# A change to a kernel

A Trainium2 kernel in raw Bass. Each change is traced through the code before it is run; then its result is given, and at the end why.

## The inputs

From the reference program:

~~~python
kernel_name = 'mk_seq_preln_d1_jaxref_r4_d991a8'
_drawn_inputs = setup_inputs
def setup_inputs(seed: int=0):
    np.random.seed(seed)
    _w = jnp.asarray
    def _L0_attn_setup():
        import jax, jax.numpy as jnp
        import numpy as np
        D_MODEL = 256
        N_HEADS = 16
        D_K = D_MODEL // N_HEADS
        THETA = 10000.0
        def _rope(x, pos):
            half = D_K // 2
            inv_freq = THETA ** (-jnp.arange(0, half, dtype=jnp.float32) * 2.0 / D_K)
            ang = pos[:, None].astype(jnp.float32) * inv_freq[None, :]
            cos, sin = (jnp.cos(ang), jnp.sin(ang))
            x1, x2 = (x[..., 0::2], x[..., 1::2])
            r1 = x1 * cos - x2 * sin
            r2 = x1 * sin + x2 * cos
            out = jnp.stack([r1, r2], axis=-1).reshape(x.shape)
            return out
        key = jax.random.key(seed)
        ks = jax.random.split(key, 5)
        b, s = (4, 512)
        sc = 1.0 / np.sqrt(D_MODEL)
        return {'x': jax.random.normal(ks[0], (b, s, D_MODEL), dtype=jnp.float32), 'Wq': jax.random.normal(ks[1], (D_MODEL, D_MODEL), dtype=jnp.float32) * sc, 'Wk': jax.random.normal(ks[2], (D_MODEL, D_MODEL), dtype=jnp.float32) * sc, 'Wv': jax.random.normal(ks[3], (D_MODEL, D_MODEL), dtype=jnp.float32) * sc, 'Wo': jax.random.normal(ks[4], (D_MODEL, D_MODEL), dtype=jnp.float32) * sc}
    _L0_attn_in = _L0_attn_setup()
    def _L0_ffn_setup():
        import jax, jax.numpy as jnp
        import numpy as np
        INT8_MAX = 127.0
        def _absmax_scale(x, axes):
            amax = jnp.max(jnp.abs(x), axis=axes, keepdims=True)
            return jnp.maximum(amax, 1e-12) / INT8_MAX
        key = jax.random.key(seed)
        k1, k2 = jax.random.split(key)
        lhs = jax.random.normal(k1, (4, 2048, 256), dtype=jnp.float32)
        rhs = jax.random.normal(k2, (256, 256), dtype=jnp.float32)
        return {'lhs': lhs, 'rhs': rhs}
    _L0_ffn_in = _L0_ffn_setup()
    _d = {'L0_attn_x': _L0_attn_in['x'], 'L0_attn_Wq': _L0_attn_in['Wq'], 'L0_attn_Wk': _L0_attn_in['Wk'], 'L0_attn_Wv': _L0_attn_in['Wv'], 'L0_attn_Wo': _L0_attn_in['Wo'], 'L0_ffn_rhs': _L0_ffn_in['rhs']}
    _x0 = _d['L0_attn_x']
    _d['L0_attn_x'] = jax.random.normal(jax.random.fold_in(jax.random.key(seed), 1), (8, 1024, 256), dtype=_x0.dtype)
    del _x0
    return _d
def setup_inputs(seed=0):
    import zlib
    import numpy as np
    out = dict(_drawn_inputs(seed))
    spreads = {}
    factors = {}
    for name, (base, spread) in spreads.items():
        noise = np.random.default_rng([zlib.crc32(name.encode()), seed]).standard_normal(out[name].shape)
        drawn = base * np.exp(spread * noise) if base else spread * noise
        out[name] = jnp.asarray(drawn.astype(out[name].dtype))
    for name, factor in factors.items():
        out[name] = (out[name] * factor).astype(out[name].dtype)
    return out
~~~

## The kernel

This version passes the check below. Parts that the changes do not touch are left out, as marked.

~~~python
from contextlib import ExitStack
import numpy as np
import concourse.bass as bass
from concourse import mybir
F32 = mybir.dt.float32
BF16 = mybir.dt.bfloat16
ALU = mybir.AluOpType
ACT = mybir.ActivationFunctionType
AX = mybir.AxisListType
RMAX = bass.bass_isa.ReduceOp.max
P = 128
B, S, D = 8, 1024, 256
HEADS, DK = 16, 16
KH = D // P
SB = S // P
GH = 4
GROUPS = HEADS // GH
HH = P // DK
STACK = 6 * DK
BANK = 512
CHUNKS = S // BANK
EPS = 1e-5
MAGIC = 1.5 * 2.0 ** 23
NEG = -1e38
# ... lines 25 to 33 stand in the diff
DIAGONAL = [n for n, (c, kb) in enumerate(COMBOS) if span(c, kb)[2]]
def max_fills():
    out = []
    for qb in range(SB):
# ... lines 38 to 53 stand in the diff
        return g + 2, range(first, first + FILLS_AT[ci])
    first = EARLY + sum(FILLS_AT[:ci])
    return g + 1, range(first, first + FILLS_AT[ci])
# ... lines 57 to 68 stand in the diff
VECTOR_SIDE = {
# ... lines 70 to 80 stand in the diff
PROLOGUE = [("xt", n) for n in range(4)] + [("qk", n) for n in range(8)] + [("v", n) for n in range(4)]
class Body:
    def __init__(self, b, tail, ahead, used_before):
        self.b, self.tail, self.ahead, self.used_before = b, tail, ahead, used_before
    def side(self, g, ci):
        for kind, n in SIDE.get((g, ci), []):
            if kind in OF_NEXT and not self.ahead or kind in OF_LAST and not self.tail:
                continue
            if kind == "mx" and g == GROUPS - 1 and not self.ahead:
                continue
            yield kind, n
    def order(self):
        return [(g, kind, n) for g in range(GROUPS) for ci in range(NC) for kind, n in self.side(g, ci)]
    def use(self, g, kind, n):
        return self.used_before + self.order().index((g, kind, n))
# ... lines 96 to 101 left out
END_USES = LAST.used_before + len(LAST.order())
def middle(b):
    return Body(b, True, True, PROLOGUE_USES + len(FIRST.order()) + (b - 1) * MID_USES)
def attention_quantised_kernel(nc, x, wqT, wkT, wvT, woT, rhs, cosT, sinT, out):
# ... lines 106 to 108 left out
    q_scratch = nc.dram_tensor("q_scratch", [B, 3, D, S], BF16, kind="Internal").ap()
    k_scratch = nc.dram_tensor("k_scratch", [B, 3, D, S], BF16, kind="Internal").ap()
# ... lines 111 to 113 left out
    with ExitStack() as ctx:
        def sb(name, shape, dt):
            return ctx.enter_context(nc.sbuf_tensor(name, shape, dt))
        def psum(name, shape, dt):
            return ctx.enter_context(nc.psum_tensor(name, shape, dt))
        def sem(name):
            return ctx.enter_context(nc.semaphore(name))
# ... lines 121 to 129 stand in the diff
        ident_b = sb("ident_b", [P, P], BF16)
        mask = sb("mask", [P, GH, P], BF16)
        minus_half = sb("minus_half", [P, SB], F32)
        xt = sb("xt", [P, SB, D], F32)
# ... lines 134 to 138 left out
        raw = [sb(f"raw_{z}", [P, S], F32) for z in "qk"]
        swapped = [sb(f"swapped_{z}", [P, S], F32) for z in "qk"]
        rotated = sb("rotated", [P, BANK], F32)
        parts = [sb(f"parts_{z}", [P, 3, S], BF16) for z in "qk"]
        v_all = sb("v_all", [P, SB, D], F32)
        stack = [[sb(f"stack_{z}{g}", [P, GH, S], BF16) for g in range(GROUPS)] for z in "qk"]
        v_unit = [sb(f"v_unit{n}", [P, SB, GH, 2 * DK], F32) for n in range(2)]
        probs = [sb(f"probs{n}", [P, GH, BANK], F32) for n in range(2)]
        maxima = sb("maxima", [P, 2, SB, GH], F32)
        neg_max = sb("neg_max", [P, SB, GH], F32)
        neg_max_parts = sb("neg_max_parts", [P, SB, GH, 2], BF16)
        max_rows = sb("max_rows", [2 * GH, S], BF16)
# ... lines 151 to 153 left out
        sums = sb("sums", [HH * SB, P], F32)
        recips = sb("recips", [P, S], F32)
        res = sb("res", [P, SB, D], F32)
        stats2 = sb("stats2", [P, 2, 6], F32)
        mean_var2 = sb("mean_var2", [P, 2, 2], F32)
        var_eps2 = sb("var_eps2", [P, 2], F32)
        rstd2 = sb("rstd2", [P, 2], F32)
        xn2 = sb("xn2", [P, 2, D], F32)
# ... lines 162 to 172 stand in the diff
        weights_loaded = sem("weights_loaded")
        tables_loaded = sem("tables_loaded")
        consts_f = sem("consts_f")
        consts_ready = sem("consts_ready")
# ... lines 177 to 191 left out
        max_taken = sem("max_taken")
        neg_max_step = sem("neg_max_step")
        max_rows_placed = sem("max_rows_placed")
        scores_ready = sem("scores_ready")
        exp_done = sem("exp_done")
        diagonal_masked = sem("diagonal_masked")
        values_added = sem("values_added")
# ... lines 199 to 211 left out
        def positive(value):
            return not isinstance(value, int) or value > 0
        block = ctx.enter_context(nc.Block())
        @block.sync
        def _(sp):
            def load_x(n):
                sp.dma_start(xt[:, :, :], x_v[n]).then_inc(x_loaded, 16)
# ... lines 219 to 226 left out
            def load_stack(n, g):
# ... lines 228 to 230 left out
                if positive(GROUPS * (n - 1) + g + 1):
                    sp.wait_ge(scores_ready, STEPS * (GROUPS * (n - 1) + g + 1))
# ... lines 233 to 238 left out
                for i in range(GH):
                    sp.dma_start(stack[0][g][STACK:STACK + 2, i, :], no_max[:, :]).then_inc(stack_loaded[g], 16)
            def move_out(b, g, body=None):
                sp.wait_ge(o_copied, 2 * (GROUPS * b + g + 1))
                sp.sem_inc(passed, 1)
                if body is not None:
                    sp.wait_ge(side_ready, body.use(1, "wo", 3) + 1)
# ... lines 246 to 251 left out
            def load_sums(b, h):
                for n in range(2):
                    sp.wait_ge(o_moved[n], 16 * (GH + 1) * (2 * b + h + 1))
                src = sum_scratch[b, HH * h:HH * (h + 1), :].rearrange("h (n s) -> (h n) s", s=P)
                sp.dma_start(sums[:, :], src).then_inc(sums_loaded, 16)
            def spread_recips(b, h):
                sp.wait_ge(sums_inverted, 2 * b + h + 1)
                dst = rec_scratch[b, HH * h:HH * (h + 1), :].rearrange("h (n s) -> (h n) s", s=P)
                sp.dma_start(dst, sums[:, :]).then_inc(recips_stored, 16)
# ... lines 261 to 268 left out
            def load_residual(n):
                if positive(64 * n):
                    sp.wait_ge(out_stored, 64 * n)
                sp.dma_start(res[:, :, :], x_v[n]).then_inc(res_loaded, 16)
            def store_out(n, j):
                sp.wait_ge(out_ready, 4 * n + j + 1)
                sp.dma_start(out_v[n, :, 2 * j:2 * j + 2, :], res[:, 2 * j:2 * j + 2, :]).then_inc(out_stored, 16)
            def run(body):
# ... lines 277 to 279 left out
                if body.tail:
# ... lines 281 to 286 left out
                    load_residual(b - 1)
                    load_stack(b, 3)
                if body.ahead:
# ... lines 290 to 300 stand in the diff
                if body.ahead:
                    store_parts(b + 1, 0, 1)
# ... lines 303 to 308 stand in the diff
                    swap_pairs(1, 0, body.emptied("qk", 5))
                    swap_pairs(1, 1, body.emptied("qk", 7))
                move_out(b, 2)
            load_x(0)
            for w, src in ((wq, wqT), (wk, wkT), (wv, wvT), (wo, woT), (rhs_f, rhs)):
# ... lines 314 to 317 left out
            for h in range(2):
                for z in range(2):
                    swap_pairs(h, z, PROLOGUE.index(("qk", 4 * h + 2 * z + 1)) + 1)
# ... lines 321 to 332 left out
            for j in range(4):
                store_out(B - 1, j)
            sp.wait_ge(out_stored, 64 * B)
            for z in range(2):
                sp.wait_ge(parts_stored[z], 32 * B)
            for n in range(2):
                sp.wait_ge(o_moved[n], 16 * (GH + 1) * 2 * B)
# ... lines 340 to 359 stand in the diff
                q0, w, diagonal = span(c, kb)
                if ci == 0:
                    pe.wait_ge(v_unit_ready, u + 1)
# ... lines 363 to 369 stand in the diff
                    last = nc.tensor.matmul(o_bank[32 * i:32 * (i + 1), q0 - BANK * c:q0 - BANK * c + w],
                                            v_unit[g % 2][:, kb, i, :], probs[ci % 2][:, i, 0:w],
                                            start=(kb == 0), stop=(kb == 4 * c + 3), skip_group_check=True)
                last.then_inc(values_added, 1)
            def max_scores(b, g, f):
                qb, _, h0, heads, k0, kw, diagonal = FILLS[f]
# ... lines 376 to 384 stand in the diff
                for i in range(heads):
                    last = nc.tensor.matmul(bank[:, i, :], stack[0][g][:, h0 + i, P * qb:P * (qb + 1)],
                                            stack[1][g][:, h0 + i, k0:k0 + kw],
                                            start=not diagonal and i == 0, stop=True, skip_group_check=True)
                last.then_inc(max_scores_ready, 1)
            def side(kind, n, use):
                if positive(use):
                    pe.wait_ge(side_free, use)
                half = side_bank[:, :].rearrange("p (s n) -> p s n", s=2)
                if kind == "xt":
                    for s in range(2):
                        for k in range(KH):
                            last = nc.tensor.transpose(side_bank[:, P * (2 * k + s):P * (2 * k + s + 1)],
                                                       xt[:, 2 * n + s, P * k:P * (k + 1)], ident_f[:, :])
                elif kind == "qk":
                    h, z, c = n // 4, n // 2 % 2, n % 2
                    for k in range(KH):
                        last = nc.tensor.matmul(side_bank[:, :], (wq, wk)[z][:, k, P * h:P * (h + 1)],
                                                xnT[:, k, BANK * c:BANK * (c + 1)], start=(k == 0), stop=(k == KH - 1))
                elif kind == "v":
                    for s in range(2):
                        for k in range(KH):
                            last = nc.tensor.matmul(half[:, s, :], xnT[:, k, P * (2 * n + s):P * (2 * n + s + 1)],
                                                    wv[:, k, :], start=(k == 0), stop=(k == KH - 1))
                elif kind == "mx":
                    for t in range(4):
                        lhs = neg_max_parts[:, 4 * n + t, :, :].rearrange("p h a -> p (h a)")
                        last = nc.tensor.matmul(side_bank[0:2 * GH, P * t:P * (t + 1)], lhs, ident_b[:, :],
                                                start=True, stop=True)
                elif kind == "wo":
                    for s in range(2):
                        for k in range(KH):
                            last = nc.tensor.matmul(half[:, s, :], attn[:, k, P * (2 * n + s):P * (2 * n + s + 1)],
                                                    wo[:, k, :], start=(k == 0), stop=(k == KH - 1))
# ... lines 419 to 425 stand in the diff
                        for k in range(KH):
                            last = nc.tensor.matmul(half[:, s, :], quantT[:, s, k, :], rhs_8[:, k, :],
                                                    start=(k == 0), stop=(k == KH - 1))
                last.then_inc(side_ready, 1)
            def side_wait(kind, n, element, unit):
                if kind == "xt":
                    pe.wait_ge(xn_ready, SB * element + 2 * n + 2)
                elif kind == "mx":
                    pe.wait_ge(neg_max_step, 3 * unit + 3)
                elif kind == "wo":
                    pe.wait_ge(attn_scaled, 2 * (element + 1))
                elif kind == "tq":
                    pe.wait_ge(tail_step, 13 * (4 * element + n + 1))
            def run(body):
                b = body.b
                for g in range(GROUPS):
                    for ci in range(NC):
                        if ci + 1 < NC:
                            nxt = (b, g, ci + 1)
                        elif g + 1 < GROUPS:
                            nxt = (b, g + 1, 0)
                        else:
                            nxt = (b + 1, 0, 0) if body.ahead else None
# ... lines 449 to 470 stand in the diff
            for use, (kind, n) in enumerate(PROLOGUE):
                side_wait(kind, n, 0, 0)
                side(kind, n, use)
            for f in range(NF):
                max_scores(0, 0, f)
            for f in range(EARLY):
                max_scores(0, 1, f)
# ... lines 478 to 485 stand in the diff
            run(LAST)
            for n in range(4):
                for step, kind in enumerate(OF_LAST):
                    side_wait(kind, n, B - 1, 0)
                    side(kind, n, END_USES + 3 * n + step)
        @block.scalar
        def _(act):
# ... lines 493 to 504 stand in the diff
                if positive(NC * u + (NC if c else 4)):
                    act.wait_ge(values_added, NC * u + (NC if c else 4))
                if c == 0:
                    if positive(16 * (GH + 1) * (2 * b + g // 2)):
                        act.wait_ge(o_moved[g % 2], 16 * (GH + 1) * (2 * b + g // 2))
                nc.scalar.activation(o_raw[g % 2][:, BANK * c:BANK * (c + 1)], o_bank[:, :], ACT.Copy)\
                    .then_inc(o_copied, 1)
            def empty(kind, n, use, element, unit):
                act.wait_ge(side_ready, use + 1)
                if kind == "xt":
                    src = side_bank[:, :].rearrange("p (k n) -> p k n", k=KH)
                    nc.scalar.activation(xnT[:, :, 2 * P * n:2 * P * (n + 1)], src, ACT.Copy).then_inc(side_free, 1)
                elif kind == "qk":
                    h, z, c = n // 4, n // 2 % 2, n % 2
                    before = ROPE_HALF * (2 * element + h - 1) + 2 * ROPE_OPS * (z + 1)
                    if not (isinstance(element, int) and element == 0 and h == 0):
                        if positive(before):
                            act.wait_ge(rope_step, before)
                    nc.scalar.activation(raw[z][:, BANK * c:BANK * (c + 1)], side_bank[:, :], ACT.Copy)\
                        .then_inc(side_free, 1)
                elif kind == "v":
                    if positive(GROUPS * element):
                        act.wait_ge(v_unit_ready, GROUPS * element)
                    src = side_bank[:, :].rearrange("p (s n) -> p s n", s=2)
                    nc.scalar.activation(v_all[:, 2 * n:2 * n + 2, :], src, ACT.Copy).then_inc(side_free, 1)
                else:
                    if positive(16 * GH * unit):
                        act.wait_ge(max_rows_placed, 16 * GH * unit)
                    nc.scalar.activation(max_rows[:, BANK * n:BANK * (n + 1)], side_bank[0:2 * GH, :], ACT.Copy)\
                        .then_inc(side_free, 1)
                    if n == 1:
                        act.wait_ge(side_free, use + 1)
                        g = place_group[0]
                        for i in range(GH):
                            act.dma_start(stack[0][g][STACK:STACK + 2, i, :], max_rows[2 * i:2 * i + 2, :])\
                                .then_inc(max_rows_placed, 16)
            place_group = [0]
            def run(body):
                b = body.b
                for g in range(GROUPS):
                    for ci in range(NC):
                        exps(b, g, ci)
                        if ci == 0 and g > 0:
                            copy_o(b, g - 1, 1)
                        elif ci == 0 and body.tail:
                            copy_o(b - 1, GROUPS - 1, 1)
                        if ci == 4:
                            copy_o(b, g, 0)
                        if ci > 0:
                            for kind, n in body.side(g, ci - 1):
                                if kind in BY_SCALAR:
                                    place_group[0] = (g + 1) % GROUPS
                                    empty(kind, n, body.use(g, kind, n), b + 1, GROUPS * b + g + 1)
            for use, (kind, n) in enumerate(PROLOGUE):
                empty(kind, n, use, 0, 0)
            for n in range(2):
                empty("mx", n, len(PROLOGUE) + n, 0, 0)
            run(FIRST)
            with act.Fori(1, B - 1) as b:
# ... lines 564 to 567 left out
        def _(dve):
            def take_max(b, g, f):
                qb, part, h0, heads, _, kw, _ = FILLS[f]
                n = NF * (GROUPS * b + g) + f
                if f == 0:
# ... lines 573 to 579 stand in the diff
                u = GROUPS * b + g
                dve.wait_ge(max_taken, NF * (u + 1))
                nc.vector.tensor_reduce(neg_max[:, :, :], maxima[:, :, :, :].rearrange("p a q h -> p q h a"),
                                        AX.X, ALU.max, negate=True).then_inc(neg_max_step, 1)
                dve.wait_ge(neg_max_step, 3 * u + 1)
                if positive(16 * GH * u):
                    dve.wait_ge(max_rows_placed, 16 * GH * u)
                nc.vector.tensor_copy(neg_max_parts[:, :, :, 0], neg_max[:, :, :]).then_inc(neg_max_step, 1)
                dve.wait_ge(neg_max_step, 3 * u + 2)
                nc.vector.tensor_tensor(neg_max_parts[:, :, :, 1], neg_max[:, :, :], neg_max_parts[:, :, :, 0],
                                        ALU.subtract).then_inc(neg_max_step, 1)
            def statistics(n, k):
                if k == 0:
                    dve.wait_ge(x_loaded, 16 * (n + 1))
                    if positive(17 * n):
                        dve.wait_ge(norm_step, 17 * n)
                    if positive(SB * n):
                        dve.wait_ge(xn_ready, SB * n)
                for s in range(4 * k, 4 * k + 4):
                    nc.vector.bn_stats(stats[:, s, :], xt[:, s, :]).then_inc(norm_step, 1)
# ... lines 600 to 609 left out
            def normalise(n, k):
                dve.wait_ge(rstd_ready, n + 1)
                for s in range(4 * k, 4 * k + 4):
                    nc.vector.tensor_scalar(xt[:, s, :], xt[:, s, :], mean_var[:, s, 0:1], rstd[:, s:s + 1],
                                            ALU.subtract, ALU.mult).then_inc(xn_ready, 1)
            def invert_sums(b, h):
                dve.wait_ge(sums_loaded, 16 * (2 * b + h + 1))
                nc.vector.reciprocal(sums[:, :], sums[:, :]).then_inc(sums_inverted, 1)
            def scale_attn(b, h):
                dve.wait_ge(recips_loaded, 16 * HH * (2 * b + h + 1))
                for n in range(2):
                    dve.wait_ge(o_moved[n], 16 * (GH + 1) * (2 * b + h + 1))
                nc.vector.tensor_tensor(attn[:, h, :], attn[:, h, :], recips[:, :], ALU.mult).then_inc(attn_scaled, 1)
            half = side_bank[:, :].rearrange("p (s n) -> p s n", s=2)
            def add_attention(n, j, use):
                t = 13 * (4 * n + j)
                dve.wait_ge(side_ready, use + 1)
# ... lines 627 to 630 left out
                dve.wait_ge(side_free, use + 1)
# ... lines 632 to 641 left out
            def quantise(n, j):
                t = 13 * (4 * n + j)
                dve.wait_ge(rstd2_ready, 4 * n + j + 1)
                for s in range(2):
                    nc.vector.tensor_scalar(xn2[:, s, :], res[:, 2 * j + s, :], mean_var2[:, s, 0:1],
                                            rstd2[:, s:s + 1], ALU.subtract, ALU.mult).then_inc(tail_step, 1)
                dve.wait_ge(tail_step, t + 7)
                nc.vector.tensor_reduce(row_amax[:, :], xn2[:, :, :], AX.X, ALU.max, apply_absolute_value=True)\
                    .then_inc(tail_step, 1)
                dve.wait_ge(tail_step, t + 8)
                nc.vector.tensor_scalar(row_scale[:, j, :], row_amax[:, :], 1e-12, 1.0 / 127.0, ALU.max, ALU.mult)\
                    .then_inc(tail_step, 1)
                dve.wait_ge(tail_step, t + 9)
                nc.vector.reciprocal(row_inv[:, :], row_scale[:, j, :]).then_inc(tail_step, 1)
                dve.wait_ge(tail_step, t + 10)
                for s in range(2):
# ... lines 658 to 664 stand in the diff
                nc.vector.tensor_scalar(quantT[:, :, :, :], side_b16, -127.0, None, ALU.max).then_inc(side_free, 1)
            def finish_rows(n, j, use):
                dve.wait_ge(side_ready, use + 1)
                if positive(4 * n + j):
                    dve.wait_ge(out_ready, 4 * n + j)
                for s in range(2):
                    last = nc.vector.scalar_tensor_tensor(out=ff_out[:, s, :], in0=half[:, s, :],
                                                          scalar=row_scale[:, j, s:s + 1], in1=rhs_scale[:, :],
                                                          op0=ALU.mult, op1=ALU.mult)
                last.then_inc(side_free, 1)
                dve.wait_ge(side_free, use + 1)
                rows = res[:, 2 * j:2 * j + 2, :]
                nc.vector.tensor_tensor(rows, rows, ff_out[:, :, :], ALU.add).then_inc(out_ready, 1)
            def run(body):
                b = body.b
                for g in range(GROUPS):
                    for ci in range(NC):
                        gf, fills = fills_at(g, ci)
                        fills = list(fills) if gf < GROUPS or body.ahead else []
                        bf, gf = (b, gf) if gf < GROUPS else (b + 1, gf - GROUPS)
                        for f in fills[:2]:
                            take_max(bf, gf, f)
                        for kind, n in body.side(g, ci):
                            use = body.use(g, kind, n)
                            if kind == "wo":
                                add_attention(b - 1, n, use)
                            elif kind == "tq":
                                copy_quantT(use)
                            elif kind == "ff":
                                finish_rows(b - 1, n, use)
                        for kind, n in VECTOR_SIDE.get((g, ci), []):
# ... lines 696 to 698 left out
                                normalise(b + 1, n)
                            elif kind == "sums" and (n == 0 or body.tail):
                                invert_sums(b - n, n)
                            elif kind == "scale" and (n == 0 or body.tail):
                                scale_attn(b - n, n)
                            elif kind == "quant" and body.tail:
                                quantise(b - 1, n)
                        for f in fills[2:]:
                            take_max(bf, gf, f)
                        if ci == AHEAD - 1 and fills:
                            negate_max(bf, gf)
            nc.vector.memset(maxima[:, 1, 0:4, :], NEG).then_inc(presets_ready, 1)
            nc.vector.memset(no_max[:, :], 0.0).then_inc(presets_ready, 1)
            for g in range(GROUPS):
                nc.vector.memset(stack[0][g][STACK:P, :, :], 0.0).then_inc(presets_ready, 1)
# ... lines 714 to 731 stand in the diff
            dve.wait_ge(rhs_step, 6)
            nc.vector.tensor_scalar(rhs_8[:, :, :], rhs_f[:, :, :], 127.0, -127.0, ALU.min, ALU.max)\
                .then_inc(rhs_step, 1)
            dve.wait_ge(presets_ready, 2 + GROUPS)
            for f in range(NF):
# ... lines 737 to 746 left out
            for n in range(4):
                use = END_USES + 3 * n
                add_attention(B - 1, n, use)
                quantise(B - 1, n)
                copy_quantT(use + 1)
                finish_rows(B - 1, n, use + 2)
        @block.gpsimd
        def _(pool):
# ... lines 755 to 763 left out
            def rope(n, h, k):
# ... lines 765 to 783 left out
                elif op == 4:
                    pool.wait_ge(rope_step, t + 4)
                    args = (r, rotated[:, :], parts[z][:, 0, cols], ALU.subtract)
                elif op == 5:
                    args = (parts[z][:, 1, cols], rotated[:, :], parts[z][:, 0, cols], ALU.subtract)
                else:
                    pool.wait_ge(rope_step, t + 6)
                    args = (parts[z][:, 2, cols], r, parts[z][:, 1, cols], ALU.subtract)
                nc.gpsimd.tensor_tensor(*args).then_inc(rope_step, 1)
            def lay_out_values(b, g, emptied):
                u = GROUPS * b + g
                if emptied is not None:
                    pool.wait_ge(side_free, emptied)
                    pool.sem_inc(passed, 1)
                if positive(NC * (u - 1)):
                    pool.wait_ge(values_added, NC * (u - 1))
                pool.sem_inc(passed, 1)
                src = v_all[:, :, GH * DK * g:GH * DK * (g + 1)].rearrange("p k (h d) -> p k h d", d=DK)
# ... lines 802 to 808 stand in the diff
                                        pattern=[[0, GH], [1, P]], channel_multiplier=-1)\
                    .then_inc(diagonal_masked, 1)
            def run(body):
                b = body.b
                for g in range(GROUPS):
                    k = 0
                    for ci in range(NC):
# ... lines 816 to 823 left out
                        for kind, n in body.side(g, ci):
                            if kind == "wo":
                                power2(b - 1, n)
                        if g in ROPE_AT and body.ahead:
# ... lines 828 to 837 left out
            for g in range(GROUPS):
                nc.gpsimd.memset(stack[1][g][STACK:P, :, :], 0.0).then_inc(consts_f, 1)
            pool.wait_ge(consts_f, 6 + GROUPS)
            for g in range(GROUPS):
                nc.gpsimd.memset(stack[1][g][STACK:STACK + 2, :, :], 1.0).then_inc(consts_f, 1)
# ... lines 843 to 847 left out
            nc.gpsimd.affine_select(out=mask[:, :, :], in_=mask[:, :, :], compare_op=ALU.is_ge, fill=NEG, base=0,
                                    pattern=[[0, GH], [-1, P]], channel_multiplier=1).then_inc(consts_f, 1)
            pool.wait_ge(consts_f, 9 + 2 * GROUPS)
# ... lines 851 to 857 stand in the diff
                if h == 0:
                    lay_out_values(0, 0, len(PROLOGUE))
            run(FIRST)
            with pool.Fori(1, B - 1) as b:
# ... lines 862 to 895 left out
~~~

## The check

Each version is built for the chip and then run in the instruction-level simulator with its race detector on. The run must end, and the outputs must be finite and agree with the reference within bounds. A version can fail by a data race, a semaphore race, a deadlock, NaN or inf, wrong values, a read of memory that it has not written, or a refusal by the build. The simulator fills memory that was never written with NaN and refuses most reads of bytes that still belong to an earlier tile.

## Change 1, to the kernel above

~~~diff
--- before.py
+++ after.py
@@ -25,9 +25,11 @@
 THETA = 10000.0
 Q_PARTS = (0, 1, 2, 0, 1, 0)
 K_PARTS = (0, 0, 0, 1, 1, 2)
-COMBOS = [(c, kb) for c in range(CHUNKS) for kb in range(4 * (c + 1))]
+COMBOS = [(0, kb) for kb in range(4)] + [(1, kb) for kb in (0, 4, 1, 5, 2, 6, 3, 7)]
 NC = len(COMBOS)
-STEPS = 2 * NC
+STEPS = GH * NC
+RING = 3
+assert STEPS % RING == 0
 def span(c, kb):
     q0 = max(BANK * c, P * kb)
     return q0, BANK * (c + 1) - q0, P * kb >= BANK * c
@@ -38,16 +40,16 @@
         ranges = [(0, 0, P * (qb + 1))] if qb < 4 else [(0, 0, BANK), (1, BANK, P * (qb + 1) - BANK)]
         for part, k0, kw in ranges:
             per = min(GH, BANK // kw)
-            per = {1: 1, 2: 2, 3: 2, 4: 4}[per] if kw != 3 * P else 1
+            per = 1 if kw >= 3 * P else 2 if kw == 2 * P or qb == 0 else 4
             for h0 in range(0, GH, per):
                 out.append((qb, part, h0, per, k0, kw, k0 + kw == P * (qb + 1)))
     return out
 FILLS = max_fills()
 NF = len(FILLS)
-FILLS_AT = [4, 3, 2, 1, 4, 4, 5, 4, 4, 3, 2, 2]
+FILLS_AT = [4, 3, 2, 1, 4, 4, 5, 3, 4, 2, 5, 2]
 AHEAD = 8
 EARLY = sum(FILLS_AT[AHEAD:])
-assert sum(FILLS_AT) == NF == 38 and len(FILLS_AT) == NC
+assert sum(FILLS_AT) == NF and NF % RING == 0 and len(FILLS_AT) == NC
 def fills_at(g, ci):
     if ci >= AHEAD:
         first = sum(FILLS_AT[AHEAD:ci])
@@ -57,12 +59,11 @@
 SIDE = {
     (0, 5): [("xt", 0)], (0, 6): [("xt", 1)], (0, 7): [("xt", 2)], (0, 8): [("mx", 0), ("mx", 1)],
     (0, 9): [("xt", 3)], (0, 10): [("qk", 0)],
-    (1, 0): [("qk", 1)], (1, 1): [("qk", 2)], (1, 2): [("wo", 0)], (1, 3): [("qk", 3)],
-    (1, 4): [("tq", 0), ("wo", 1)], (1, 5): [("ff", 0)], (1, 6): [("tq", 1), ("wo", 2)],
-    (1, 7): [("ff", 1)], (1, 8): [("mx", 0), ("mx", 1), ("tq", 2)], (1, 9): [("ff", 2), ("wo", 3)],
-    (1, 11): [("tq", 3)],
-    (2, 0): [("ff", 3)], (2, 1): [("qk", 4)], (2, 4): [("qk", 5)], (2, 5): [("qk", 6)], (2, 6): [("qk", 7)],
-    (2, 8): [("mx", 0), ("mx", 1)],
+    (1, 0): [("qk", 1)], (1, 1): [("qk", 2)], (1, 2): [("wo", 0)], (1, 3): [("qk", 3)], (1, 4): [("wo", 1)],
+    (1, 5): [("tq", 0)], (1, 6): [("wo", 2)], (1, 7): [("ff", 0)], (1, 8): [("mx", 0), ("mx", 1)],
+    (1, 9): [("wo", 3)], (1, 10): [("tq", 1)], (1, 11): [("ff", 1)],
+    (2, 0): [("tq", 2)], (2, 1): [("ff", 2)], (2, 2): [("qk", 4)], (2, 3): [("tq", 3)], (2, 4): [("ff", 3)],
+    (2, 5): [("qk", 5)], (2, 6): [("qk", 6)], (2, 7): [("qk", 7)], (2, 8): [("mx", 0), ("mx", 1)],
     (3, 0): [("v", 0)], (3, 2): [("v", 1)], (3, 4): [("v", 2)], (3, 6): [("v", 3)],
     (3, 8): [("mx", 0), ("mx", 1)],
 }
@@ -70,11 +71,11 @@
     (0, 2): [("stats", 0)], (0, 3): [("stats", 1)], (0, 4): [("norm", 0), ("sums", 1)], (0, 5): [("norm", 1)],
     (0, 8): [("scale", 1)],
     (1, 3): [("quant", 0)], (1, 5): [("quant", 1)], (1, 7): [("quant", 2)], (1, 10): [("quant", 3)],
-    (2, 4): [("sums", 0)], (2, 8): [("scale", 0)],
+    (2, 5): [("sums", 0)], (2, 10): [("scale", 0)],
 }
 ROPE_OPS = 7
 ROPE_HALF = 4 * ROPE_OPS
-ROPE_AT = {1: [0, 2, 2, 1, 3, 4, 3, 3, 3, 3, 2, 2], 3: [2, 2, 2, 1, 3, 3, 3, 3, 3, 2, 2, 2]}
+ROPE_AT = {1: [0, 1, 2, 1, 4, 3, 3, 3, 4, 2, 3, 2], 3: [3, 2, 2, 1, 3, 3, 3, 2, 3, 2, 3, 1]}
 assert all(sum(v) == ROPE_HALF for v in ROPE_AT.values())
 BY_SCALAR = ("xt", "qk", "v", "mx")
 OF_NEXT, OF_LAST = ("xt", "qk", "v"), ("wo", "tq", "ff")
@@ -121,9 +122,7 @@
         wq, wk, wv, wo = (sb(f"w{c}", [P, KH, D], F32) for c in "qkvo")
         rhs_f = sb("rhs_f", [P, KH, D], F32)
         rhs_8 = sb("rhs_8", [P, KH, D], BF16)
-        rhs_amax = sb("rhs_amax", [P, D], F32)
         rhs_scale = sb("rhs_scale", [P, D], F32)
-        rhs_inv = sb("rhs_inv", [P, D], F32)
         cos_t = sb("cos_t", [P, S], F32)
         sin_t = sb("sin_t", [P, S], F32)
         ident_f = sb("ident_f", [P, P], F32)
@@ -162,11 +161,12 @@
         row_amax = sb("row_amax", [P, 2], F32)
         row_scale = sb("row_scale", [P, 4, 2], F32)
         row_inv = sb("row_inv", [P, 2], F32)
-        quant_8 = sb("quant_8", [P, 2, D], BF16)
+        quant_8 = [sb(f"quant_8_{n}", [P, 2, D], BF16) for n in range(2)]
         quantT = sb("quantT", [P, 2, KH, P], BF16)
         ff_out = sb("ff_out", [P, 2, D], F32)
-        scores = [psum(f"scores{n}", [P, 2, BANK], F32) for n in range(2)]
-        max_bank = [psum(f"max_bank{n}", [P, BANK], F32) for n in range(2)]
+        rhs_amax, rhs_inv = ff_out[:, 0, :], ff_out[:, 1, :]
+        scores = [psum(f"scores{n}", [P, BANK], F32) for n in range(RING)]
+        max_bank = [psum(f"max_bank{n}", [P, BANK], F32) for n in range(RING)]
         o_bank = psum("o_bank", [P, BANK], F32)
         side_bank = psum("side_bank", [P, BANK], F32)
         side_b16 = side_bank[:, 0:BANK // 2].bitcast(BF16).rearrange("p (s k n) -> p s k n", s=2, k=KH)
@@ -290,11 +290,10 @@
                     swap_pairs(0, 0, body.emptied("qk", 1))
                     swap_pairs(0, 1, body.emptied("qk", 3))
                 if body.tail:
-                    for j in range(3):
-                        store_out(b - 1, j)
+                    store_out(b - 1, 0)
                 move_out(b, 0, body if body.tail else None)
                 if body.tail:
-                    store_out(b - 1, 3)
+                    store_out(b - 1, 1)
                 if body.ahead:
                     store_parts(b + 1, 0, 0)
                 move_out(b, 1)
@@ -303,6 +302,9 @@
                 load_sums(b, 0)
                 if body.ahead:
                     load_stack(b + 1, 0)
+                if body.tail:
+                    store_out(b - 1, 2)
+                    store_out(b - 1, 3)
                 spread_recips(b, 0)
                 if body.ahead:
                     load_stack(b + 1, 1)
@@ -340,20 +342,17 @@
             sp.wait_ge(recips_stored, 32 * B)
         @block.tensor
         def _(pe):
-            def score_pair(b, g, ci, pair):
+            def key_scores(b, g, ci, i):
                 u = GROUPS * b + g
-                step = STEPS * u + 2 * ci + pair
-                if ci == 0 and pair == 0:
+                step = GH * ci + i
+                if step == 0:
                     pe.wait_ge(max_rows_placed, 16 * GH * (u + 1))
-                if positive(step - 1):
-                    pe.wait_ge(exp_done, step - 1)
+                if positive(STEPS * u + step - RING + 1):
+                    pe.wait_ge(exp_done, STEPS * u + step - RING + 1)
                 q0, w, _ = span(*COMBOS[ci])
                 kb = COMBOS[ci][1]
-                for j in range(2):
-                    i = 2 * pair + j
-                    last = nc.tensor.matmul(scores[pair][:, j, 0:w], stack[1][g][:, i, P * kb:P * (kb + 1)],
-                                            stack[0][g][:, i, q0:q0 + w], start=True, stop=True)
-                last.then_inc(scores_ready, 1)
+                nc.tensor.matmul(scores[step % RING][:, 0:w], stack[1][g][:, i, P * kb:P * (kb + 1)],
+                                 stack[0][g][:, i, q0:q0 + w], start=True, stop=True).then_inc(scores_ready, 1)
             def values(b, g, ci):
                 u = GROUPS * b + g
                 c, kb = COMBOS[ci]
@@ -363,7 +362,7 @@
                 if kb == 0:
                     if positive(2 * u + c):
                         pe.wait_ge(o_copied, 2 * u + c)
-                pe.wait_ge(exp_done, STEPS * u + 2 * ci + 2)
+                pe.wait_ge(exp_done, STEPS * u + GH * (ci + 1))
                 if diagonal:
                     pe.wait_ge(diagonal_masked, len(DIAGONAL) * u + DIAGONAL.index(ci) + 1)
                 for i in range(GH):
@@ -376,9 +375,9 @@
                 n = NF * (GROUPS * b + g) + f
                 if f == 0:
                     pe.wait_ge(stack_loaded[g], 16 * 16 * (b + 1))
-                if positive(n - 1):
-                    pe.wait_ge(max_taken, n - 1)
-                bank = max_bank[f % 2][:, 0:heads * kw].rearrange("p (h k) -> p h k", h=heads)
+                if positive(n - RING + 1):
+                    pe.wait_ge(max_taken, n - RING + 1)
+                bank = max_bank[f % RING][:, 0:heads * kw].rearrange("p (h k) -> p h k", h=heads)
                 if diagonal:
                     nc.tensor.matmul(bank[:, :, kw - P:kw], ident_b[:, :], mask[:, 0:heads, :],
                                      start=True, stop=False, skip_group_check=True)
@@ -419,7 +418,7 @@
                 elif kind == "tq":
                     for s in range(2):
                         for k in range(KH):
-                            last = nc.tensor.transpose(side_b16[:, s, k, :], quant_8[:, s, P * k:P * (k + 1)],
+                            last = nc.tensor.transpose(side_b16[:, s, k, :], quant_8[n % 2][:, s, P * k:P * (k + 1)],
                                                        ident_b[:, :])
                 else:
                     for s in range(2):
@@ -449,22 +448,18 @@
                         gf, fills = fills_at(g, ci)
                         fills = list(fills) if gf < GROUPS or body.ahead else []
                         bf, gf = (b, gf) if gf < GROUPS else (b + 1, gf - GROUPS)
-                        if nxt is not None:
-                            score_pair(*nxt, 0)
-                        for f in fills[0:1]:
-                            max_scores(bf, gf, f)
-                        if nxt is not None:
-                            score_pair(*nxt, 1)
-                        for f in fills[1:2]:
-                            max_scores(bf, gf, f)
-                        for kind, n in body.side(g, ci):
-                            element = b + 1 if kind in OF_NEXT else b - 1
-                            side_wait(kind, n, element, GROUPS * b + g + 1)
-                            side(kind, n, body.use(g, kind, n))
-                        for f in fills[2:3]:
-                            max_scores(bf, gf, f)
+                        for i in range(GH):
+                            if nxt is not None:
+                                key_scores(*nxt, i)
+                            if i == 2:
+                                for kind, n in body.side(g, ci):
+                                    element = b + 1 if kind in OF_NEXT else b - 1
+                                    side_wait(kind, n, element, GROUPS * b + g + 1)
+                                    side(kind, n, body.use(g, kind, n))
+                            for f in fills[i:i + 1]:
+                                max_scores(bf, gf, f)
                         values(b, g, ci)
-                        for f in fills[3:]:
+                        for f in fills[GH:]:
                             max_scores(bf, gf, f)
             pe.wait_ge(consts_ready, 1)
             pe.wait_ge(weights_loaded, 16 * 5)
@@ -478,8 +473,8 @@
             for n in range(2):
                 side_wait("mx", n, 0, 0)
                 side("mx", n, len(PROLOGUE) + n)
-            score_pair(0, 0, 0, 0)
-            score_pair(0, 0, 0, 1)
+            for i in range(GH):
+                key_scores(0, 0, 0, i)
             run(FIRST)
             with pe.Fori(1, B - 1) as b:
                 run(middle(b))
@@ -493,12 +488,12 @@
             def exps(b, g, ci):
                 u = GROUPS * b + g
                 _, w, _ = span(*COMBOS[ci])
-                for pair in range(2):
-                    act.wait_ge(scores_ready, STEPS * u + 2 * ci + pair + 1)
-                    if pair == 0:
-                        if positive(NC * u + ci - 1):
-                            act.wait_ge(values_added, NC * u + ci - 1)
-                    nc.scalar.activation(probs[ci % 2][:, 2 * pair:2 * pair + 2, 0:w], scores[pair][:, :, 0:w],
+                for i in range(GH):
+                    step = GH * ci + i
+                    act.wait_ge(scores_ready, STEPS * u + step + 1)
+                    if i == 0 and positive(NC * u + ci - 1):
+                        act.wait_ge(values_added, NC * u + ci - 1)
+                    nc.scalar.activation(probs[ci % 2][:, i, 0:w], scores[step % RING][:, 0:w],
                                          ACT.Exp, scale=float(DK) ** -0.5).then_inc(exp_done, 1)
             def copy_o(b, g, c):
                 u = GROUPS * b + g
@@ -573,7 +568,7 @@
                     if positive(3 * (GROUPS * b + g)):
                         dve.wait_ge(neg_max_step, 3 * (GROUPS * b + g))
                 dve.wait_ge(max_scores_ready, n + 1)
-                bank = max_bank[f % 2][:, 0:heads * kw].rearrange("p (h k) -> p h k", h=heads)
+                bank = max_bank[f % RING][:, 0:heads * kw].rearrange("p (h k) -> p h k", h=heads)
                 nc.vector.tensor_reduce(maxima[:, part, qb, h0:h0 + heads], bank, AX.X, ALU.max)\
                     .then_inc(max_taken, 1)
             def negate_max(b, g):
@@ -658,7 +653,7 @@
                     nc.vector.tensor_scalar(xn2[:, s, :], xn2[:, s, :], row_inv[:, s:s + 1], MAGIC,
                                             ALU.mult, ALU.add).then_inc(tail_step, 1)
                 dve.wait_ge(tail_step, t + 12)
-                nc.vector.tensor_scalar(quant_8[:, :, :], xn2[:, :, :], MAGIC, 127.0, ALU.subtract, ALU.min)\
+                nc.vector.tensor_scalar(quant_8[j % 2][:, :, :], xn2[:, :, :], MAGIC, 127.0, ALU.subtract, ALU.min)\
                     .then_inc(tail_step, 1)
             def copy_quantT(use):
                 dve.wait_ge(side_ready, use + 1)
@@ -714,18 +709,18 @@
             statistics(0, 0)
             statistics(0, 1)
             dve.wait_ge(weights_loaded, 16 * 5)
-            nc.vector.tensor_reduce(rhs_amax[:, :], rhs_f[:, :, :].rearrange("p k n -> p n k"), AX.X, ALU.max,
+            nc.vector.tensor_reduce(rhs_amax, rhs_f[:, :, :].rearrange("p k n -> p n k"), AX.X, ALU.max,
                                     apply_absolute_value=True).then_inc(rhs_step, 1)
             normalise(0, 0)
             normalise(0, 1)
             dve.wait_ge(rhs_reduced, 1)
-            nc.vector.tensor_scalar(rhs_scale[:, :], rhs_inv[:, :], 1e-12, 1.0 / 127.0, ALU.max, ALU.mult)\
+            nc.vector.tensor_scalar(rhs_scale[:, :], rhs_inv, 1e-12, 1.0 / 127.0, ALU.max, ALU.mult)\
                 .then_inc(rhs_step, 1)
             dve.wait_ge(rhs_step, 2)
-            nc.vector.reciprocal(rhs_amax[:, :], rhs_scale[:, :]).then_inc(rhs_step, 1)
+            nc.vector.reciprocal(rhs_amax, rhs_scale[:, :]).then_inc(rhs_step, 1)
             dve.wait_ge(rhs_step, 3)
             for k in range(KH):
-                nc.vector.tensor_tensor(rhs_f[:, k, :], rhs_f[:, k, :], rhs_amax[:, :], ALU.mult).then_inc(rhs_step, 1)
+                nc.vector.tensor_tensor(rhs_f[:, k, :], rhs_f[:, k, :], rhs_amax, ALU.mult).then_inc(rhs_step, 1)
             dve.wait_ge(rhs_step, 5)
             nc.vector.tensor_scalar(rhs_f[:, :, :], rhs_f[:, :, :], MAGIC, MAGIC, ALU.add, ALU.subtract)\
                 .then_inc(rhs_step, 1)
@@ -802,7 +797,7 @@
                 nc.gpsimd.tensor_copy(v_unit[g % 2][:, :, :, 0:DK], src).then_inc(v_unit_ready, 1)
             def mask_diagonal(b, g, ci):
                 u = GROUPS * b + g
-                pool.wait_ge(exp_done, STEPS * u + 2 * ci + 2)
+                pool.wait_ge(exp_done, STEPS * u + GH * (ci + 1))
                 pool.sem_inc(passed, 1)
                 block_ = probs[ci % 2][:, :, 0:P]
                 nc.gpsimd.affine_select(out=block_, in_=block_, compare_op=ALU.is_ge, fill=zero, base=0,
@@ -851,7 +846,7 @@
             nc.gpsimd.sem_inc(consts_ready, 1)
             power(0)
             pool.wait_ge(rhs_step, 1)
-            nc.gpsimd.partition_all_reduce(rhs_inv[:, :], rhs_amax[:, :], P, RMAX).then_inc(rhs_reduced, 1)
+            nc.gpsimd.partition_all_reduce(rhs_inv, rhs_amax, P, RMAX).then_inc(rhs_reduced, 1)
             for h in range(2):
                 for k in range(ROPE_HALF):
                     rope(0, h, k)
~~~

### Trace

1. The hunks in order.
- Constants: `COMBOS` interleaves chunk 1 as kb 0,4,1,5,2,6,3,7; `STEPS = GH * NC` = 48; `RING = 3`.
- `max_fills`: new `per` rule; `FILLS_AT` and its assert.
- `SIDE`, `VECTOR_SIDE`, `ROPE_AT`: slots of tq, ff, wo, qk, sums, scale and rope operations.
- Allocations: `rhs_amax` and `rhs_inv` become views of `ff_out`; `quant_8` becomes two buffers; `scores` is three one-bank tensors and `max_bank` is three.
- Sync queue: `store_out` calls moved.
- Tensor queue: `key_scores` does one head per step; waits in `values` and `max_scores` renumbered; `tq` reads `quant_8[n % 2]`; the loop body is reordered with sides at `i == 2`.
- Scalar queue: `exps` does one head per step.
- Vector queue: ring bank in `take_max`, `quant_8[j % 2]`, rhs views.
- Pool queue: `mask_diagonal` wait and all-reduce operands.

2. Counts. `NC` is 4 + 8 = 12 and 48 % 3 = 0. Fills: qb 0 gives 2 and qb 1 gives 2; qb 2 and 3 give 4 each; qb 4 gives 4+1, qb 5 gives 4+2, qb 6 gives 4+4, qb 7 gives 4+4. The total is 12 + 27 = 39, and 39 % 3 = 0. `FILLS_AT` sums to 4+3+2+1+4+4+5+3 = 26 plus 4+2+5+2 = 13, so 39. The asserts hold, and the bank `f % RING` stays continuous across units.

3. Combos. Diagonal indices are 0,1,2,3,5,7,9,11, eight of them, and `DIAGONAL.index(ci)` follows the list. In chunk 1, kb = 0 comes first (ci 4, w = 512, `start=True`) and kb = 7 last (ci 11, `stop`). `copy_o` with c = 0 waits for 4 values and with c = 1 for 12, which still matches.

4. PSUM: 3 + 3 + 1 + 1 = 8 banks, the number the Trainium skill's PSUM page gives. Each head's score tile is at most 512 fp32, one bank.

5. Score ring. Global step n waits `exp_done` >= n - 2, so the exponential of step n-3, the last reader of that bank, is complete. For n = 3 the wait is 1; for n = 48 it is 46. The max ring has the same form on `max_taken`. No overlap in a bank.

6. Max fills with several heads: `per` exceeds 1 only for diagonal ranges, at widths 128 and 256. The mask matmul starts the bank and clears its bits; the head matmuls then add on the mask's columns and overwrite elsewhere. heads * kw is at most 512.

7. `quant_8`. Does quantise 2 at (1,7) overwrite buffer 0 before tq 0 has read it? tq 0 is at (1,5), where the vector queue passes `dve.wait_ge(side_ready, use + 1)` in `copy_quantT`. Quantise 3 at (1,10) writes buffer 1; tq 1 is also at (1,10), and the side loop comes before `VECTOR_SIDE`, so the wait comes first. `quantT` alternates tq 0, ff 0, tq 1, ff 1, tq 2, ff 2, tq 3, ff 3, each `finish_rows` waiting before the next copy. `tail_step` order stays add 0, quant 0, add 1, quant 1 and so on.

8. The rhs views. Vector writes `ff_out[:, 0, :]` and increments `rhs_step`; Pool waits 1, reads it and writes `ff_out[:, 1, :]`; vector waits `rhs_reduced`. The last read of `rhs_amax` is covered by `dve.wait_ge(rhs_step, 5)`, before any `finish_rows`. Both operands are [P, 256] views in SBUF. Closed.

9. Sync queue. `store_out(b - 1, 1)` needs ff 1 at (1,11). `store_out(b - 1, 3)` needs ff 3 at (2,4), and `spread_recips` follows it, needing the sums inversion at (2,5). `load_sums` and `load_stack(b + 1, 0)` are queued before `store_out(b - 1, 2)` and `store_out(b - 1, 3)`, so the sums wait at (2,5) and the stack wait at (2,8) are not held behind them. The printed lines show no cycle here.

10. Tensor loop order with sides. For each ci the queue now holds: key 0, fill, key 1, fill, key 2, all sides of (g, ci), fill, key 3, fill, values, then any fills of `fills[GH:]`. Previously both score pairs of the next combo preceded the sides. The scalar queue per ci does `exps(b, g, ci)` for all four heads, then empties the sides of (g, ci-1). Can a side on the tensor queue wait for an emptying that itself stands behind key 3?

11. One side in a slot: b = 0, (0,6), xt 1. Its wait is for xt 0 to be emptied. The scalar queue empties xt 0 at ci = 6 after `exps(0, 0, 6)`, whose four heads were issued during tensor ci = 5. Its `values_added` wait is 5, met by values 0 to 4. It proceeds.

12. Two sides in a slot: b = 0, (0,8), `[("mx", 0), ("mx", 1)]`. `FIRST` has `ahead` true, and in any case the "mx" skip applies only to g = 3. The tensor queue at ci = 8 works for nxt = (0, 0, 9): key steps 36, 37, 38 bring `scores_ready` to 39. Then mx 0 runs and raises `side_ready`. Then mx 1 executes `pe.wait_ge(side_free, use)`, whose threshold counts mx 0's emptying, because `use` is one above mx 0's.

13. Who empties mx 0? "mx" is in `BY_SCALAR`, so only `empty` on the scalar queue, reached at ci = 9 through `body.side(g, ci - 1)`. Before it stands `exps(b, g, 9)`, whose head i = 3 executes `act.wait_ge(scores_ready, STEPS * u + step + 1)` with step 39, so a wait for 40. The 40th increment comes from `key_scores` with i = 3, which follows the sides on the tensor queue.

14. Is there another way out? Could exps(9) be held earlier by something else? It needs `values_added` >= 8, met by values 0 to 7, and heads 0 to 2 have their scores. Could the tensor engine pass the wait? The Trainium skill's TensorE page allows only weight loads to move ahead; matmuls stay in program order. Nothing else increments `side_free` here: the vector queue's increments belong to wo, tq and ff, absent from this slot. So tensor waits for scalar and scalar waits for tensor, on every schedule.

15. Why the prologue does not show it: there mx 0 and mx 1 are emptied by a direct loop with no `exps` between, and the four `key_scores(0, 0, 0, i)` come later. Step 3 of those needs `exp_done` 1, which `exps(0, 0, 0)` supplies after head 0. That part advances.

16. Weighing. Ring counts, bank use, aliases and the double buffer close. The cycle of steps 12 to 14 is certain and is met in the first body at group 0, combo 8, before any wo, tq or ff side runs. The forecast is a deadlock: key step 39 stands behind mx 1, mx 1 behind the emptying of mx 0, and that behind the exponential of step 39.

Verdict before the run: it deadlocks (chance of passing: 3 in 100).

### Result

The version deadlocked.

~~~text
DeadlockException: Deadlock detected!
simulate(): machine quiescent with 55 timeline(s) still parked — deadlock:
  core 0 I-10180: parked on SemWait { wait: SyncWait { sync_type: semaphore, id: 128, ant_name: Some("exp_done"), wait_mode: sem_ge_imm, wait_value: Some(40), wait_reg: None }, receive_overhead_ns: 8 }
  core 0 I-1306: parked on SemWait { wait: SyncWait { sync_type: semaphore, id: 112, ant_name: Some("side_free"), wait_mode: sem_ge_imm, wait_value: Some(22), wait_reg: None }, receive_overhead_ns: 29 }
~~~

## Trying a fix

Steps 12 to 14 found it. The message's `side_free` wait for 22 is mx 1 (20 uses before `FIRST`'s first mx, its index 3 giving 23, less one), hmm-free count aside; `exp_done` 40 needs key step 39, queued behind mx 1. All four `key_scores` must precede the sides.

~~~diff
--- before.py
+++ after.py
@@ -452,5 +452,5 @@
                             if nxt is not None:
                                 key_scores(*nxt, i)
-                            if i == 2:
+                            if i == GH - 1:
                                 for kind, n in body.side(g, ci):
                                     element = b + 1 if kind in OF_NEXT else b - 1
~~~

With the sides after `key_scores(*nxt, 3)`, `exps(b, g, 9)` has all four heads and mx 0 can be emptied, which frees mx 1. The sides now also stand behind `fills[2]`, but that fill waits only for the previous slot's last fill, which the vector queue takes before it waits on a side; `fills[3]` stays after. The remaining risk is a later fault in the rearranged tail or in left-out lines. Chance of passing: 84 in 100.

The patched version passed the check.

The patched version passes, so the move cures the cycle, slots (1, 8), (2, 8) and (3, 8) included; it was not run on a chip. The sides give up their place ahead of `fills[2]` and the last head. The count "20 uses before `FIRST`'s first mx, its index 3 giving 23, less one" is false: 16 + 2 + 3 = 21 uses come before mx 0, and mx 1, at index 4, is use 22; "hmm-free" means nothing. "must precede" is too strong: to break this cycle it is enough that mx 1 follows `key_scores(*nxt, 3)`, and mx 0 may stay ahead of it.

## Why change 1 failed

Circular semaphore waits between in-order queues stop both on every schedule; the rule comes from the code. The Trainium skill's TensorE page keeps matmuls in program order, so a chip would hang too. The kernel before the change kept the same mx pairs, protected by issuing both calls of `score_pair` for the next combo ahead of the sides.

The trace in hindsight. The forecast before the run was right; steps 12 to 14 decided it and hold. Recounted: 12 + 27 = 39 fills, 26 + 13 = 39 in `FILLS_AT`, diagonal indices 0, 1, 2, 3, 5, 7, 9, 11, and 8 banks.

Step 12's "`FIRST` has `ahead` true" rests on left-out lines, but the mx pair at g = 0 runs either way. Step 9 rests partly on left-out waits of the sync queue. The failing run settled the cycle only; the patched version ran to the end, past the later slots, the `quant_8` buffers and `finish_rows`, and its pass bears out their closing in steps 5 to 9.

To carry over. When work is moved within an in-order queue, check whether any wait in it counts on a step that another queue reaches only after work that now stands behind that wait; here the second use of one bank waited for an emptying behind the last producer step.
